# A change to a kernel

A Trainium2 kernel in raw Bass. Each change is traced through the code before it is run; then its result is given, and at the end why.

## The inputs

From the reference program:

~~~python
kernel_name = 'mk_adaln_ffn_d2_seqx_r8_19e266'
~~~

The reference program's inputs, by name, type and shape:

~~~text
x: float32 [16, 128, 128]
fside_BxSxS_0: float32 [16, 128, 128]
itok_B_18_1004: int32 [16]
itok_B_0_2: int32 [16]
L0_cond_Wq: float32 [128, 128]
L0_cond_bq: float32 [128]
L0_cond_Wk: float32 [128, 128]
L0_cond_bk: float32 [128]
L0_cond_Wv: float32 [128, 128]
L0_cond_bv: float32 [128]
L0_cond_Wo: float32 [128, 128]
L0_cond_bo: float32 [128]
L0_cond_b_prev: float32 [1, 1, 128]
L0_cond_b_self: float32 [1, 1, 128]
L0_ffn_gate_w: float32 [128, 24]
L0_ffn_gate_b: float32 [24]
L0_ffn_w1: float32 [24, 128, 512]
L0_ffn_b1: float32 [24, 512]
L0_ffn_w2: float32 [24, 512, 128]
L0_ffn_b2: float32 [24, 128]
L1_cond_W1: float32 [128, 32]
L1_cond_b1: float32 [32]
L1_cond_v: float32 [32]
L1_ffn_gate_w: float32 [8, 128]
L1_ffn_w_gate: float32 [8, 128, 176]
L1_ffn_w_up: float32 [8, 128, 176]
L1_ffn_w_down: float32 [8, 176, 128]
L1_ffn_sw_gate: float32 [128, 352]
L1_ffn_sw_up: float32 [128, 352]
L1_ffn_sw_down: float32 [352, 128]
~~~

## The kernel

This version passes the check below. Parts that the changes do not touch are left out, as marked.

~~~python
from contextlib import ExitStack
import concourse.bass as bass
from concourse import mybir
ALU = mybir.AluOpType
ACT = mybir.ActivationFunctionType
AX_X = mybir.AxisListType.X
F32 = mybir.dt.float32
BF16 = mybir.dt.bfloat16
I32 = mybir.dt.int32
U32 = mybir.dt.uint32
P = 128
B = 16
# ... lines 13 to 17 left out
E0, F0 = 24, 512
# ... lines 19 to 21 left out
RING = 4
# ... lines 23 to 28 left out
EXTRA_MAX = B * 2
EXTRA = EXTRA_MAX + 1
YROWS = B * P * 2 + 1
# ... lines 32 to 50 left out
def attention_moe_kernel(nc, a, out, xs0_dram, ys_dram, xs1_dram, ys1_dram):
    ctx = ExitStack()
    with ctx:
        def sb(name, shape, dt=F32):
            return ctx.enter_context(nc.sbuf_tensor(name, shape, dt))
        def bank(name):
            return ctx.enter_context(nc.psum_tensor(name, [P, 512], F32))
        def sem(name):
            return ctx.enter_context(nc.semaphore(name))
# ... lines 60 to 62 left out
        before = sb("before", [P, P], BF16)
# ... lines 64 to 127 left out
        y_token = sb("y_token", [P, 1])
        ws = [sb(f"ws{i}", [P, H]) for i in range(2)]
        ps = [sb(f"ps{i}", [P, NJ, P]) for i in range(2)]
        pT = [sb(f"pT{i}", [P, NJ * P]) for i in range(2)]
        den, rec = sb("den", [P, H]), sb("rec", [P, H])
        t1, t2 = sb("t1", [P, P]), sb("t2", [P, P])
        att = [sb(f"att{i}", [P, P]) for i in range(2)]
        attT = [sb(f"attT{i}", [P, P]) for i in range(2)]
        rows_all = sb("rows_all", [P, 2, B, RW])
        rows = [rows_all[:, k, :, :] for k in range(2)]
        lg = sb("lg", [P, E0])
        top8 = sb("top8", [P, 8])
        topi = sb("topi", [P, 8], U32)
        topf = sb("topf", [P, 2])
        picked = [sb(f"picked{i}", [P, E0], BF16) for i in range(2)]
        onehot = sb("onehot", [P, B, 2, E0])
        gap = sb("gap", [P, B])
        held = sb("held", [P, E0])
        rank = sb("rank", [P, E0])
        rsel = sb("rsel", [P, 2, E0])
        slotf = sb("slotf", [P, B, 2])
        slots = sb("slots", [P, B, 2], U32)
        gelu_warm = sb("gelu_warm", [P, 1])
        g1, g2, eg = sb("g1", [P, B]), sb("g2", [P, B]), sb("eg", [P, B])
        cnt, cnt4 = sb("cnt", [P, E0]), sb("cnt4", [P, E0])
        most4 = sb("most4", [P, 1])
        ntf = sb("ntf", [P, E0])
        nti = sb("nti", [P, E0], I32)
        incl = sb("incl", [P, E0])
        below, under = sb("below", [P, E0]), sb("under", [P, E0])
        ej, tj = sb("ej", [P, 1]), sb("tj", [P, 1])
        table = sb("table", [P, 2])
        pad_level = sb("pad_level", [P, 1])
        pow32 = sb("pow32", [1, RING])
        pow64 = sb("pow64", [1, RING])
        pow2048 = sb("pow2048", [1, 2])
        packed = sb("packed", [1, 2 * EXTRA_MAX])
        wordf = sb("wordf", [1, EXTRA_MAX // RING + EXTRA_MAX // 2])
        round_words = sb("round_words", [1, EXTRA_MAX // RING], I32)
        offset_words = sb("offset_words", [1, EXTRA_MAX // 2], I32)
        cnt_early, full, upto = (sb(n, [P, E0]) for n in ("cnt_early", "full", "upto"))
        turn_e, at_e, sel_e = (sb(n, [P, E0]) for n in ("turn_e", "at_e", "sel_e"))
        first_e, late_e = sb("first_e", [P, 1]), sb("late_e", [P, 1])
        packed_e = sb("packed_e", [1, E0])
        wordf_e = sb("wordf_e", [1, E0 // RING])
        order_words = sb("order_words", [1, E0 // RING], I32)
        of_ej, cj, over = sb("of_ej", [P, E0]), sb("cj", [P, 1]), sb("over", [P, 1])
        spread = sb("spread", [P, P], BF16)
# ... lines 176 to 182 stand in the diff
        w1 = [sb(f"w1_{r}", [P, F0 + C0]) for r in ring]
        w2_all = sb("w2_all", [P, E0, C0 * P])
        xT = [sb(f"xT{i}", [P, P]) for i in range(2)]
        hT = [sb(f"hT{i}", [P, C0, P]) for i in range(2)]
        yb = [sb(f"yb{r}", [P, P]) for r in ring]
        w2_r = [t[:, :, :].rearrange("p j k -> p (j k)") for t in ps] + [t[:, :] for t in pT]
        b2_r = [t[:, :] for t in att + attT]
        y12 = [qexp[0][:, 2 * BLK * i:2 * BLK * (i + 1), :].rearrange("p (b k) d -> p b k d", k=2) for i in range(2)]
        mix1, mix2, ms, pe_ = (qexp[1][:, BLK * i:BLK * (i + 1), :] for i in range(4))
        xr = [sb(f"xr{i}", [P, BLK, P]) for i in range(2)]
        yy = [qexp[i // 2][:, 2 * BLK * (i % 2):2 * BLK * (i % 2 + 1), :].rearrange("p (b k) d -> p b k d", k=2) for i in range(NB)]
        late = w2_all[:, :, :].rearrange("p e f -> p (e f)")
        part = lambda n, m=1: late[:, W * n:W * (n + m)]
        x2 = part(0, 4).rearrange("p (b d) -> p b d", b=B)
        x2T = [part(4), part(23)]
        th = sb("th", [A1, W])
        nm = sb("nm", [P, BLK])
        psum_ = sb("psum_", [P, BLK])
        sc_, rs_ = sb("sc_", [P, BLK]), sb("rs_", [P, BLK])
        pn = part(5).rearrange("p (b d) -> p b d", b=BLK)
        pnT = part(6)
        plT = [part(n) for n in (7, 8, 14, 15)]
        fill = sb("fill", [P, RW])
        l8 = sb("l8", [P, BLK, E1])
        ls10, e10 = (sb(n, [P, BLK, E1 + 2]) for n in ("ls10", "e10"))
        z8 = sb("z8", [P, BLK])
        top1 = sb("top1", [P, BLK, 8])
        topi1 = sb("topi1", [P, BLK, 8], U32)
        topf1 = sb("topf1", [P, BLK, 2])
        oh1 = sb("oh1", [P, BLK, 2, E1])
        pickb = sb("pickb", [P, BLK, E1], BF16)
        held1 = sb("held1", [P, NB + 1, E1])
        region1 = sb("region1", [P, E1])
        rank1 = sb("rank1", [P, BLK, E1])
        rsel1 = sb("rsel1", [P, BLK, 2, E1])
        placef1 = sb("placef1", [P, 2 * BLK])
        places1 = sb("places1", [P, B, 2], U32)
        s8, r8 = sb("s8", [P, BLK]), sb("r8", [P, BLK])
        gs1 = sb("gs1", [P, BLK, 2])
        nti1 = sb("nti1", [P, NB, E1], I32)
        ntf1 = sb("ntf1", [P, NB, E1])
        under_level = sb("under_level", [P, LEVELS1, E1])
        at_level, past1, under1 = (sb(n, [P, LEVELS1]) for n in ("at_level", "past1", "under1"))
        lev1, base1, turn1 = (sb(n, [P, 1]) for n in ("lev1", "base1", "turn1"))
        alive1, prefix1, sel1 = (sb(n, [P, E1]) for n in ("alive1", "prefix1", "sel1"))
        table1 = sb("table1", [P, 2])
        most1 = sb("most1", [P, NB - 1])
        upto1 = sb("upto1", [P, NB - 1, E1])
# ... lines 231 to 240 left out
        sg = [part(9 + i) for i in range(2)]
        hsh = [part(11 + c) for c in range(NS1)]
        xt1 = [late[:, 16 * W + RW * r:16 * W + RW * (r + 1)] for r in range(RING1)]
        yb1 = [late[:, 16 * W + RW * RING1 + P * r:16 * W + RW * RING1 + P * (r + 1)] for r in range(RING1)]
        xT1 = [part(22)[:, P * i:P * (i + 1)] for i in range(2)]
        ht1 = [spare[:, 1024 + 256 * i:1280 + 256 * i] for i in range(2)]
        hT1 = [spare[:, 1536 + 256 * i:1792 + 256 * i] for i in range(2)]
        sg1 = [spare[:, 2048 + 256 * i:2048 + 256 * i + F1] for i in range(2)]
        w_att = sem("w_att")
        w_rest = sem("w_rest")
        w_l1 = sem("w_l1")
        pool_const = sem("pool_const")
        dve_const = sem("dve_const")
        cb_in_ps = sem("cb_in_ps")
        cb_ready = sem("cb_ready")
        wog_ready = sem("wog_ready")
        s_in = [sem(f"s_in{i}") for i in range(2)]
        t_in_ps = sem("t_in_ps")
        a_in_ps = sem("a_in_ps")
        qb_ready = sem("qb_ready")
        t1_ready = sem("t1_ready")
        mid_in_ps = sem("mid_in_ps")
        mid_read = sem("mid_read")
        z_in_ps = sem("z_in_ps")
        kqv_in_ps = sem("kqv_in_ps")
        kT_ready = sem("kT_ready")
        kA_ready = sem("kA_ready")
        rows_masked = sem("rows_masked")
        prod_ready = sem("prod_ready")
        qexp_pool = sem("qexp_pool")
        v_ready = sem("v_ready")
        shift_ready = sem("shift_ready")
        ws_ready = sem("ws_ready")
        top_ready = sem("top_ready")
        oT_ready = sem("oT_ready")
        v_zeroed = sem("v_zeroed")
        kexp_ready = sem("kexp_ready")
        exp_done = sem("exp_done")
        pT_in_ps = sem("pT_in_ps")
        pT_ready = sem("pT_ready")
        pv_done = sem("pv_done")
        att_ready = sem("att_ready")
        att_in_ps = sem("att_in_ps")
        attT_ready = sem("attT_ready")
        q_in_ps = sem("q_in_ps")
        a_ready = sem("a_ready")
        picks_ready = sem("picks_ready")
        slots_ready = sem("slots_ready")
        slots_cast = sem("slots_cast")
# ... lines 290 to 296 stand in the diff
        chain_o = sem("chain_o")
        firsts_filled = sem("firsts_filled")
        lg_ready = sem("lg_ready")
        xa_ready = sem("xa_ready")
        chain_q = sem("chain_q")
        chain_n = sem("chain_n")
        chain_m = sem("chain_m")
        chain_l = sem("chain_l")
# ... lines 305 to 311 stand in the diff
        table_in_ps = sem("table_in_ps")
        plan_ready = sem("plan_ready")
        gap_exp = sem("gap_exp")
        biases_in = sem("biases_in")
        w2_in = sem("w2_in")
        tile_in = [sem(f"tile_in{r}") for r in ring]
        xT_in_ps = sem("xT_in_ps")
        xT_ready = sem("xT_ready")
        hid_in_ps = sem("hid_in_ps")
        gelu_done = sem("gelu_done")
        y_ready = sem("y_ready")
        weights_kept = sem("weights_kept")
        y_out = [sem(f"y_out{r}") for r in ring]
        y12_in = [sem(f"y12_in{i}") for i in range(2)]
        xr_in = [sem(f"xr_in{i}") for i in range(2)]
        x2_ready = sem("x2_ready")
        x2T_in_ps = sem("x2T_in_ps")
        x2T_ready = sem("x2T_ready")
        th_in_ps = sem("th_in_ps")
        th_done = sem("th_done")
        bend_in_ps = sem("bend_in_ps")
        bend_ready = sem("bend_ready")
        pool_exp = sem("pool_exp")
        pn_ready = sem("pn_ready")
        pn_in_ps = sem("pn_in_ps")
        pnT_ready = sem("pnT_ready")
        pl_in_ps = sem("pl_in_ps")
        plT_ready = sem("plT_ready")
        ro_in_ps = sem("ro_in_ps")
        ro_ready = sem("ro_ready")
        lg1_in_ps = sem("lg1_in_ps")
        ls_ready = sem("ls_ready")
        e_done = sem("e_done")
        picks1_ready = sem("picks1_ready")
        rank1_in_ps = sem("rank1_in_ps")
        places_ready = sem("places_ready")
        gates1_ready = sem("gates1_ready")
        gu_in_ps = sem("gu_in_ps")
        silu_done = sem("silu_done")
        hsh_ready = sem("hsh_ready")
        out_acc = sem("out_acc")
        shared_in = sem("shared_in")
        filled = sem("filled")
        ht1_zero = sem("ht1_zero")
        rows_sent = sem("rows_sent")
        plan1_ready = sem("plan1_ready")
        xt1_in = [sem(f"xt1_in{r}") for r in range(RING1)]
        xT1_in_ps = sem("xT1_in_ps")
        xT1_ready = sem("xT1_ready")
        gu1_in_ps = sem("gu1_in_ps")
        silu1_done = sem("silu1_done")
        ht1_ready = sem("ht1_ready")
        hT1_in_ps = sem("hT1_in_ps")
        hT1_ready = sem("hT1_ready")
        y1_in_ps = sem("y1_in_ps")
        yb1_ready = sem("yb1_ready")
        y1_sent = [sem(f"y1_sent{r}") for r in range(RING1)]
        yy_in = [sem(f"yy_in{k}") for k in range(NB)]
        ob_ready = sem("ob_ready")
        ob_out = sem("ob_out")
        table1_ready = sem("table1_ready")
        table1_in_ps = sem("table1_in_ps")
        bounds1_ready = sem("bounds1_ready")
        psT = banks[0:2]
        psA = banks[2:4]
        psY, psZ, psX, psO = banks[4:8]
        VW = DH + 1
        ps_ks, ps_k = psY[:, 0:P], psY[:, P:2 * P]
        ps_self = psY[:, 2 * P:2 * P + H]
        ps_rank, ps_tot = (psY[:, 2 * P + H + E0 * k:2 * P + H + E0 * (k + 1)] for k in range(2))
        ps_a = psY[:, 2 * P + H + 2 * E0:3 * P + H + 3 * E0]
        ps_order = psY[0:1, 3 * P + H + 3 * E0:3 * P + H + 4 * E0]
        ps_wog, ps_lb = (ps_a[:, E0 * n:E0 * (n + 1)] for n in range(2))
        ps_v1 = psZ[:, 0:H * VW].rearrange("p (h c) -> p h c", c=VW)
        ps_q = psZ[:, H * VW:H * VW + P]
        ps_att = psZ[:, H * VW + P:H * VW + 2 * P]
        ps_vs = [psX[:, n * P:(n + 1) * P] for n in range(2)]
        ps_o = psX[:, 2 * P:4 * P]
        ps_chain, ps_rows = banks[4:6], banks[6:8]
        ps_gate, ps_up = (banks[0], banks[2]), (banks[1], banks[3])
        def place(g, t):
            return 2 * NG * (g // 2) + 2 * t + g % 2
        FIRST_CONSTS = 7
        CONSTS = 17
        ALL_CONSTS = CONSTS + 32
        KEYS_MASKED, HEADS_MASKED = 3, 6
        STEPS = B + 6
        LOADS = 6
        def active(i, lag):
            return 0 <= i - lag < B
# ... lines 402 to 409 stand in the diff
            return eng.value_load(round_words[0:1, bass.ds(n, 1)], min_val=0, max_val=32 ** RING - 1)
        def of_round(word, r):
            return clamped((word // 32 ** r) % 32, E0 - 1)
        def order_word(eng, n):
            return eng.value_load(order_words[0:1, n:n + 1], min_val=0, max_val=64 ** RING - 1)
        def of_order(word, r):
            return clamped((word // 64 ** r) % 32, E0 - 1)
        block = ctx.enter_context(nc.Block())
        @block.sync
        def _(sp):
            def load(i):
                atleast(sp, mid_in_ps, i - 1)
                sp.dma_start(xfT[i % 2][:, :], a["xfT"][i]).then_inc(s_in[i % 2], 16)
            load(0)
            sp.dma_start(first_w[:, :], a["first_w"]).then_inc(w_att, 16)
            sp.dma_start(ints[:, :], a["ints"]).then_inc(w_att, 16)
            load(1)
            sp.dma_start(wog[:, 0:P], a["L0_cond_Wo"]).then_inc(w_rest, 16)
            sp.dma_start(rest_w[:, :], a["rest_w"]).then_inc(w_rest, 16)
            sp.wait_ge(pool_const, CONSTS)
            xs0_m = xs0_dram.rearrange("(m p) d -> m p d", p=P)
            sp.dma_start(xs0_dram.rearrange("(e m p) d -> m p e d", p=P, m=RUNS0)[0], fill[:, :].unsqueeze(1).broadcast_to([P, E0, RW])).then_inc(firsts_filled, 16)
            for i in range(2, LOADS):
                load(i)
            sp.dma_start(second_w[:, :], a["second_w"]).then_inc(w_l1, 16)
            sp.dma_start(wgu1[:, :, :], a["wgu1"].rearrange("d (e f) -> d e f", e=E1)).then_inc(w_l1, 16)
            sp.dma_start(wda1[:, :, :], a["L1_ffn_w_down"].rearrange("e f d -> f e d")[0:P]).then_inc(w_l1, 16)
            sp.dma_start(wdb1[:, :, :], a["wdb1"].rearrange("f (e d) -> f e d", e=E1)).then_inc(w_l1, 16)
            sp.dma_start(wsd[:, :, :], a["wsd"].rearrange("f (c d) -> f c d", c=NS1)).then_inc(w_l1, 16)
            def keep_w2(e):
                for k in range(e, e + 2):
                    sp.dma_start(w2_all[:, k, :], a["L0_ffn_w2"][k]).then_inc(w2_in, 16)
            for i in range(4, LOADS):
                keep_w2(2 * (i - 4))
            sp.dma_start(b2_all, a["L0_ffn_b2"].unsqueeze(0).broadcast_to([P, E0, P])).then_inc(biases_in, 16)
            sp.wait_ge(pool_const, ALL_CONSTS)
            xs1_t = xs1_dram.rearrange("(g m p) d -> g p m d", p=P, m=FILL_TILES)
            for i in range(LOADS, B):
                load(i)
                keep_w2(2 * (i - 4))
                sp.dma_start(xs1_t[i - LOADS], fill[:, :].unsqueeze(1).broadcast_to([P, FILL_TILES, RW])).then_inc(filled, 16)
            w1_d = a["L0_ffn_w1"]
            def load_xr(k):
                sp.dma_start(xr[k % 2][:, :, :], a["x"][BLK * k:BLK * (k + 1)].rearrange("b t d -> t b d")).then_inc(xr_in[k % 2], 16)
            def load_y12(k):
                sp.dma_start(y12[k % 2], ys_dram[1:YROWS, :].rearrange("(b t k) d -> t b k d", t=P, k=2)[:, BLK * k:BLK * (k + 1), :, :]).then_inc(y12_in[k % 2], 16)
            def load_w1(r, e):
                sp.dma_start(w1[r][:, :], w1_d[bass.ds(e, 1)].rearrange("o d f -> (o d) f")).then_inc(tile_in[r], 16)
# ... lines 458 to 464 left out
            for n in range(E0 // RING):
                if n > 0:
                    word = order_word(sp, n)
                for r in ring:
                    j, e = RING * n + r, of_order(word, r)
                    late = (word // (64 ** r * 32)) % 2
                    if n > 0:
                        sp.wait_ge(xT_ready, j - RING + 1)
                    sp.wait_ge(lists_full, late + 1)
                    sp.dma_start(xt[r][:, :], xs0_m[bass.ds(e * RUNS0, 1)].rearrange("o p d -> (o p) d")).then_inc(xt_in[r], 16)
# ... lines 475 to 481 left out
            with sp.Fori(0, nr) as n:
                experts = round_word(sp, n)
                offsets = [sp.value_load(offset_words[0:1, bass.ds(2 * n + h, 1)], min_val=0, max_val=2048 ** 2 - 1) for h in range(2)]
                for r in ring:
# ... lines 486 to 488 left out
                    sp.wait_ge(xT_ready, E0 - RING + 1 + j)
                    sp.dma_start(xt[r][:, :], xs0_dram[bass.ds(e * REGION0 + row, P), :]).then_inc(xt_in[r], 16)
                    sp.wait_ge(gelu_done, C0 * (E0 - RING + 1 + j))
                    load_w1(r, e)
            sp.wait_ge(xT_ready, E0 - RING + 1 + RING * nr)
            sp.dma_start(xt[0][:, :], xs0_m[0]).then_inc(xt_in[0], 16)
            for r in ring:
                sp.wait_ge(y_out[r], whole)
            load_y12(0)
            for r in ring:
                sp.wait_ge(y_out[r], 16 * (E0 // RING) + 16 * nr)
# ... lines 500 to 508 left out
            for j in range(TILES1):
# ... lines 510 to 515 left out
                sp.dma_start(xt1[r][:, :], xs1_j[bass.ds(m, 1)].rearrange("o p d -> (o p) d")).then_inc(xt1_in[r], 16)
# ... lines 517 to 533 left out
        def _(pool):
# ... lines 535 to 560 left out
            done(g.iota(fill[:, P:P + 1].bitcast(U32), pattern=[[0, 1]], base=YS1 + 1, channel_multiplier=1))
            assert steps[0] == CONSTS
            def second_layer_constants(i):
# ... lines 564 to 568 left out
                    done(g.memset(clozebias[:, :], 0.0))
                    done(select(clozebias[:, :], ALU.not_equal, [[-1, P]], 0, 1, -BIG))
                if i == 1:
                    for k in range(2):
                        done(g.iota(rows[k][:, :, P:P + 1].bitcast(U32), pattern=[[2 * P, B], [0, 1]], base=k + 1, channel_multiplier=2))
                    done(g.memset(rows_all[:, :, :, P + 1:P + 2], 0.0))
                    for t in range(RING):
                        done(g.memset(pow32[0:1, t:t + 1], float(32 ** t)))
                        done(g.memset(pow64[0:1, t:t + 1], float(64 ** t)))
                    done(g.memset(pow2048[0:1, 0:1], 1.0))
                    done(g.memset(pow2048[0:1, 1:2], 2048.0))
                    for t in range(8):
                        done(g.memset(pow8[0:1, t:t + 1], float(8 ** t)))
                    for t in range(3):
                        done(g.memset(pow256[0:1, t:t + 1], float(256 ** t)))
                    done(g.iota(region1[:, :], pattern=[[REGION, E1]], base=0, channel_multiplier=0, allow_small_or_imprecise_dtypes=True))
                    done(g.iota(held1[:, 0, :], pattern=[[REGION, E1]], base=0, channel_multiplier=0, allow_small_or_imprecise_dtypes=True))
                    assert steps[0] == ALL_CONSTS
            def expand(b):
                if b == 0:
                    pool.wait_ge(rows_masked, 1)
                    pool.wait_ge(chain_c, HEADS_MASKED)
                atleast(pool, a_in_ps, 4 * (b - 1))
                if b > 0:
                    pool.wait_ge(kA_ready, b + 1)
                    g.tensor_tensor(kexp[b % 2], kA[:, :].unsqueeze(1).broadcast_to([P, NG, P]),
                                    rowmask[:, :].unsqueeze(2).broadcast_to([P, NG, P]), ALU.mult).then_inc(kexp_ready, 1)
                pool.wait_ge(qb_ready, b + 1)
                g.tensor_tensor(qexp[b % 2][:, 0:NJ, :], qb[:, :].unsqueeze(1).broadcast_to([P, NJ, P]),
                                headmask[:, :].unsqueeze(2).broadcast_to([P, NJ, P]), ALU.mult).then_inc(qexp_pool, 1)
            def send_tokens(b):
                pool.wait_ge(slots_ready, b + 1)
                g.tensor_copy(slots[:, b, :], slotf[:, b, :]).then_inc(slots_cast, 1)
                pool.wait_ge(slots_cast, b + 1)
                pool.wait_ge(a_ready, b + 1)
                if b == 0:
                    pool.wait_ge(firsts_filled, 16)
                for k in range(2):
                    g.indirect_dma_start(xs0_dram, bass.IndirectOffsetOnAxis(ap=slots[:, b, k:k + 1], axis=0),
                                         rows[k][:, b, :], None).then_inc(scattered_early if b < EARLY else scattered_late, 16)
            pool.sem_inc(lists_full, 1)
            for i in range(1, STEPS + 1):
                if active(i, 7):
                    send_tokens(i - 7)
                if active(i, 1):
                    expand(i - 1)
                second_layer_constants(i - 1)
            pool.wait_ge(scattered_late, 32 * (B - EARLY))
            pool.sem_inc(lists_full, 1)
# ... lines 618 to 626 stand in the diff
                pool.wait_ge(y_ready, e + 1)
# ... lines 628 to 644 stand in the diff
                pool.wait_ge(gates1_ready, k + 1)
                for t in range(BLK):
                    b = BLK * k + t
                    for s in range(2):
                        g.indirect_dma_start(xs1_dram, bass.IndirectOffsetOnAxis(ap=places1[:, b, s:s + 1], axis=0),
                                             rows[s][:, b, :], None).then_inc(rows_sent, 16)
            add_residual(2)
            add_residual(3)
            for k in range(NB):
                send_rows(k)
            for j in range(TILES1):
                r = j % RING1
                pool.wait_ge(yb1_ready, j + 1)
                pool.wait_ge(xt1_in[r], 16 * (j // RING1 + 1))
                g.indirect_dma_start(ys1_dram, bass.IndirectOffsetOnAxis(ap=xt1[r][:, P:P + 1].bitcast(U32), axis=0),
                                     yb1[r][:, :], None, bounds_check=YS1, oob_is_err=False).then_inc(y1_sent[r], 16)
        @block.tensor
        def _(pe):
            pe.wait_ge(w_att, 16 * 2)
            pe.wait_ge(pool_const, FIRST_CONSTS)
            for n, (w, c) in enumerate(((wk, 0), (wk, 1), (wq, 1))):
                mm_ = pe.matmul(psY[:, n:n + 1], w, cols[:, c:c + 1], start=True, stop=True)
            mm_.then_inc(cb_in_ps, 1)
            def scores(b, g):
                if not 0 <= b < B:
                    return
                if g == 0:
                    pe.wait_ge(qexp_pool, b + 1)
                    pe.wait_ge(kexp_ready, b + 1)
                atleast(pe, exp_done, 4 * b + (g - 1))
                pe.matmul(psA[g % 2][:, :], qexp[b % 2][:, g, :], kexp[b % 2].rearrange("p g k -> p (g k)"), start=True, stop=True).then_inc(a_in_ps, 1)
            def turned_weights(b, g):
                if not 0 <= b < B:
                    return
                pe.wait_ge(exp_done, 4 * b + (g + 1))
                atleast(pe, pT_ready, 4 * b + (g - 1))
                for j in range(NJ):
                    m = pe.transpose(psT[g % 2][:, j * P:(j + 1) * P], ps[g % 2][:, j, :], ident[:, :])
                m.then_inc(pT_in_ps, 1)
            def weighted_values(b, g):
                if not 0 <= b < B:
                    return
                pe.wait_ge(pT_ready, 4 * b + (g + 1))
                if g == 0:
                    pe.wait_ge(v_ready, b + 1)
                    atleast(pe, oT_ready, b)
                a, o = g // 2, g % 2
                for t in range(NG):
                    at = 32 * place(g, t) - 16 * o
                    m = pe.matmul(psO[32 * t:32 * (t + 1), a * P:(a + 1) * P], v_flat[b % 3][:, at:at + 32],
# ... lines 695 to 697 left out
            for i in range(1, STEPS):
# ... lines 699 to 765 left out
                elif active(i, 3):
# ... lines 767 to 784 left out
            def up(j, r, n, first):
                pe.wait_ge(tile_in[r], 16 * (n + 1))
                pe.wait_ge(xT_ready, j + 1)
# ... lines 788 to 796 left out
            def w2_ordered(j):
                e = of_order(words0[j // RING], j % RING)
                return lambda c: w2_all[:, bass.ds(e, 1), c * P:(c + 1) * P].rearrange("p o d -> p (o d)")
            def down_extra(j, r):
                pe.wait_ge(weights_kept, 2 * j + 3)
# ... lines 802 to 804 left out
            for j in range(E0):
# ... lines 806 to 811 left out
                if j == TABLE_TILE:
                    pe.wait_ge(table_ready, 1)
                    pe.wait_ge(y_ready, TABLE_TILE - 1)
# ... lines 815 to 819 left out
                if j > 0:
                    if j >= 3:
                        pe.wait_ge(y_ready, j - 2)
                    down(j - 1, (j - 1) % RING, w2_ordered(j - 1))
            nr = pe.value_load(rounds[0:1, 0:1], min_val=EXTRA_MIN // RING, max_val=EXTRA_MAX // RING)
            first_extra = E0 // RING
            def extra(j, r, n):
                up(E0 + j, r, n + first_extra, False)
                transpose_tile(E0 + 1 + j, (r + 1) % RING, n + first_extra + (r + 1) // RING)
                pe.wait_ge(y_ready, E0 - 2 + j)
# ... lines 830 to 839 left out
            pe.wait_ge(y_ready, E0 - 2 + nr * RING)
# ... lines 841 to 908 left out
            pe.wait_ge(y_ready, E0 + nr * RING)
# ... lines 910 to 970 left out
            def up1(j):
# ... lines 972 to 975 left out
                pe.matmul(banks[2 + j % 2][:, 0:2 * F1], xT1[j % 2][:, :], wgu1[:, bass.ds(e, 1), :].rearrange("p o f -> p (o f)"),
# ... lines 977 to 984 left out
            def down1(j):
# ... lines 986 to 990 left out
                pe.matmul(y, hT1[j % 2][:, 0:P], wda1[:, bass.ds(e, 1), :].rearrange("p o d -> p (o d)"), start=True, stop=False)
                pe.matmul(y, hT1[j % 2][:, P:2 * P], wdb1[:, bass.ds(e, 1), :].rearrange("p o d -> p (o d)"), start=False, stop=True).then_inc(y1_in_ps, 1)
# ... lines 993 to 1005 left out
        def _(act):
# ... lines 1007 to 1009 left out
            def weights(b, g):
# ... lines 1011 to 1014 left out
                for t in range(NG):
                    h = place(g, t)
# ... lines 1017 to 1173 left out
        def _(dve):
# ... lines 1175 to 1349 left out
                if i == EARLY + 5:
                    find_order()
                if 2 * i < B:
                    valid_keys(2 * i)
                    cc.join()
                if 2 * i == B:
                    types_constants()
                if i == 1:
                    dve.wait_ge(pool_const, CONSTS)
            ct = Chain(chain_t, 60)
            ct.start(0)
            cr.start(B - 1)
            cr.k = 3
            cr.join()
            def plan(piece):
                if piece == 0:
                    ct.link(v.tensor_tensor(cnt[:, :], held[:, :], region_of[:, :], ALU.subtract))
                    ct.link(v.tensor_scalar(nti[:, :], cnt[:, :], -1.0, None, ALU.add))
                    ct.link(v.tensor_scalar(nti[:, :], nti[:, :], 7, None, ALU.arith_shift_right))
                    ct.link(v.tensor_scalar(ntf[:, :], nti[:, :], 0.0, None, ALU.max))
                    ct.add(v.tensor_tensor_scan(incl[:, :], ones_e[:, :], ntf[:, :], 0.0, ALU.mult, ALU.add))
                if piece == 1:
                    ct.join()
                    ct.link(v.tensor_scalar(below[:, :], incl[:, :], iota_p[:, 0:1], None, ALU.is_le))
                    ct.add(v.tensor_reduce(ej[:, :], below[:, :], AX_X, ALU.add))
                    ct.link(v.tensor_tensor(under[:, :], below[:, :], incl[:, :], ALU.mult))
                    ct.add(v.tensor_reduce(tj[:, :], under[:, :], AX_X, ALU.max))
                if piece == 2:
                    ct.join()
                    ct.add(v.scalar_tensor_tensor(out=of_ej[:, :], in0=iota_e[:, :], scalar=ej[:, 0:1], in1=cnt[:, :], op0=ALU.is_equal, op1=ALU.mult))
                    ct.link(v.scalar_tensor_tensor(out=tj[:, :], in0=iota_p[:, :], scalar=1.0, in1=tj[:, :], op0=ALU.add, op1=ALU.subtract))
                    ct.add(v.tensor_reduce(cj[:, :], of_ej[:, :], AX_X, ALU.add))
                    ct.add(v.tensor_scalar(table[:, 0:1], ej[:, :], float(E0 - 1), None, ALU.min))
                    ct.add(v.tensor_scalar(tj[:, :], tj[:, :], float(P), None, ALU.mult))
                if piece == 3:
                    ct.join()
                    ct.link(v.scalar_tensor_tensor(out=over[:, :], in0=tj[:, :], scalar=float(P), in1=cj[:, :], op0=ALU.add, op1=ALU.subtract))
                    ct.link(v.tensor_scalar(over[:, :], over[:, :], 0.0, float(P), ALU.max, ALU.min))
                    ct.add(v.tensor_scalar(spread[:, :], ident[:, :], over[:, 0:1], None, ALU.mult))
                    ct.link(v.tensor_tensor(tj[:, :], tj[:, :], over[:, :], ALU.subtract))
                    ct.add(v.tensor_scalar(pad_level[:, :], ej[:, :], float(E0), float((B - 1) * P), ALU.is_lt, ALU.mult))
                    ct.join()
                    ct.link(v.tensor_tensor(table[:, 1:2], tj[:, :], pad_level[:, :], ALU.min))
                    ct.add(v.tensor_scalar(table[:, 1:2], table[:, 1:2], 0.0, None, ALU.max))
                    ct.join()
                    v.engine_nop().then_inc(table_ready, 1)
            def take_xT(j, r, n, known):
                dve.wait_ge(xt_in[r], 16 * (n + 1))
                place = xt[r][:, P:P + 1].bitcast(U32)
# ... lines 1399 to 1407 stand in the diff
                v.tensor_copy(xT[r % 2][:, :], banks[5 - r % 2][:, 0:P]).then_inc(xT_ready, 1)
            def take_y(j, r, n, b2):
                dve.wait_ge(t_in_ps, j + 1)
                atleast(dve, y_out[r], 16 * n)
                v.tensor_tensor(yb[r][:, :], banks[6 + r % 2][:, 0:P], b2, ALU.add).then_inc(y_ready, 1)
            def b2_ordered(j):
                e = of_order(words0[j // RING], j % RING)
                return b2_all[:, bass.ds(e, 1), :].rearrange("p o d -> p (o d)")
            def read_table():
                dve.wait_ge(table_in_ps, 1)
                cc.join()
                ct.add(v.tensor_scalar(masks[:, :], banks[7][:, 2 * P:2 * P + EXTRA], iota_p[:, 0:1], DROP, ALU.is_gt, ALU.mult))
                ct.add(v.tensor_tensor(packed[:, 0:EXTRA_MAX].rearrange("p (n r) -> p n r", r=RING), banks[7][0:1, 0:EXTRA_MAX].rearrange("p (n r) -> p n r", r=RING),
                                       pow32[:, :].unsqueeze(1).broadcast_to([1, EXTRA_MAX // RING, RING]), ALU.mult))
                ct.link(v.tensor_tensor(packed[:, EXTRA_MAX:].rearrange("p (n r) -> p n r", r=2), banks[7][0:1, P:P + EXTRA_MAX].rearrange("p (n r) -> p n r", r=2),
                                        pow2048[:, :].unsqueeze(1).broadcast_to([1, EXTRA_MAX // 2, 2]), ALU.mult))
                ct.add(v.tensor_reduce(wordf[:, 0:EXTRA_MAX // RING], packed[:, 0:EXTRA_MAX].rearrange("p (n r) -> p n r", r=RING), AX_X, ALU.add))
                ct.link(v.tensor_reduce(wordf[:, EXTRA_MAX // RING:], packed[:, EXTRA_MAX:].rearrange("p (n r) -> p n r", r=2), AX_X, ALU.add))
                ct.add(v.tensor_copy(round_words[:, :], wordf[:, 0:EXTRA_MAX // RING]))
                ct.add(v.tensor_copy(offset_words[:, :], wordf[:, EXTRA_MAX // RING:]))
                ct.link(v.tensor_reduce(most4[:, :], cnt4[:, :], AX_X, ALU.max))
                ct.add(v.tensor_scalar(nti[:, 0:1], incl[:, E0 - 1:E0], float(RING - 1), None, ALU.add))
                ct.link(v.tensor_scalar(most4[:, :], most4[:, :], float(P), 16.0, ALU.is_gt, ALU.mult))
                ct.link(v.tensor_scalar(rounds[:, 0:1], nti[:, 0:1], 2, None, ALU.arith_shift_right))
                ct.link(v.tensor_copy(rounds_f[:, 0:1], rounds[:, 0:1]))
                ct.link(v.tensor_tensor(rounds_f[:, 1:2], rounds_f[:, 0:1], most4[:, :], ALU.mult))
                ct.link(v.tensor_scalar(rounds[:, 1:2], rounds_f[:, 1:2], 16.0 * E0 / RING, None, ALU.add))
                v.engine_nop().then_inc(plan_ready, 1)
            def gates():
                dve.wait_ge(gap_exp, 1)
                ct.link(v.tensor_scalar(g1[:, :], eg[:, :], 1.0, None, ALU.add))
                ct.link(v.reciprocal(g1[:, :], g1[:, :]))
                ct.link(v.tensor_tensor(g2[:, :], g1[:, :], eg[:, :], ALU.mult))
            across = lambda t: t[:, :].unsqueeze(1).broadcast_to([P, BLK, P])
            along = lambda t, k: t[:, BLK * k:BLK * (k + 1)].unsqueeze(2).broadcast_to([P, BLK, P])
            cb = Chain(chain_b, 5 * NB + 1)
            def pool_bias(n):
                k, stage = n // 5, n % 5
                t, m = poolbias[:, BLK * k:BLK * (k + 1), :], term[:, BLK * k:BLK * (k + 1), :]
                cb.join()
                if stage == 0:
                    cb.add(v.tensor_tensor(t, across(prebias), along(is_pre, k), ALU.mult))
                if stage == 1:
                    cb.add(v.tensor_tensor(m, across(postbias), along(is_post, k), ALU.mult))
                if stage == 3:
                    cb.add(v.tensor_tensor(m, across(clozebias), along(is_cloze, k), ALU.mult))
                if stage in (2, 4):
                    cb.add(v.tensor_tensor(t, t, m, ALU.add))
            dve.wait_ge(biases_in, 16)
            dve.wait_ge(pool_const, ALL_CONSTS)
            words0 = []
            take_xT(0, 0, 0, True)
            for j in range(E0):
                take_xT(j + 1, (j + 1) % RING, (j + 1) // RING, True)
                if j % RING == 0:
                    words0.append(order_word(dve, j // RING))
                if j == TABLE_TILE:
                    read_table()
                if j == TABLE_TILE + 1:
                    gates()
                if j > 0:
                    take_y(j - 1, (j - 1) % RING, (j - 1) // RING, b2_ordered(j - 1))
                if j < 4:
                    plan(j)
                else:
                    pool_bias(j - 4)
# ... lines 1474 to 1479 stand in the diff
                v.tensor_copy(w2_r[r], w2_all[:, bass.ds(e, 1), :].rearrange("p o f -> p (o f)")).then_inc(weights_kept, 1)
                v.tensor_copy(b2_r[r], b2_all[:, bass.ds(e, 1), :].rearrange("p o d -> p (o d)")).then_inc(weights_kept, 1)
            def extra_y(n, r):
                dve.wait_ge(weights_kept, 2 * (RING * n + r + 2))
                take_y(E0 + RING * n + r, r, n + first_extra, b2_r[r])
            dve.sem_inc(weights_kept, 2)
            extra_xT(0, 0)
            word = dve.value_load(round_words[0:1, 0:1], min_val=0, max_val=32 ** RING - 1)
            keep_weights(word, 0)
            take_y(E0 - 1, (E0 - 1) % RING, (E0 - 1) // RING, b2_ordered(E0 - 1))
            for r in range(1, RING):
                extra_xT(0, r)
                keep_weights(word, r)
                extra_y(0, r - 1)
            with dve.Fori(1, nr) as n:
                extra_xT(n, 0)
                word = round_word(dve, n)
                keep_weights(word, 0)
                extra_y(n - 1, RING - 1)
                for r in range(1, RING):
                    extra_xT(n, r)
                    keep_weights(word, r)
                    extra_y(n, r - 1)
            extra_y(nr - 1, RING - 1)
            cx = Chain(chain_x, 1000)
            def mixing(k):
                blk = slice(BLK * k, BLK * (k + 1))
                dve.wait_ge(y12_in[k % 2], 16 * (k // 2 + 1))
                dve.wait_ge(xa_ready, k + 1)
                for t in range(BLK):
                    b = BLK * k + t
                    cx.add(v.scalar_tensor_tensor(out=mix1[:, t, :], in0=y12[k % 2][:, t, 0, :], scalar=g1[:, b:b + 1], in1=xr[k % 2][:, t, :],
                                                  op0=ALU.mult, op1=ALU.add))
                cx.join()
                for t in range(BLK):
                    b = BLK * k + t
                    m = v.scalar_tensor_tensor(out=x2[:, b, :], in0=y12[k % 2][:, t, 1, :], scalar=g2[:, b:b + 1], in1=mix1[:, t, :],
                                               op0=ALU.mult, op1=ALU.add)
                m.then_inc(x2_ready, 1)
            def bend(k):
                dve.wait_ge(bend_in_ps, k + 1)
                if k >= 1:
                    dve.wait_ge(pool_exp, k)
                blk = slice(BLK * k, BLK * (k + 1))
                cx.link(v.tensor_tensor(ms[:, :, :], ps_chain[k % 2][:, :].rearrange("p (b l) -> p b l", b=BLK), poolbias[:, blk, :], ALU.add))
                v.tensor_reduce(nm[:, :], ms[:, :, :], AX_X, ALU.max, negate=True).then_inc(bend_ready, 1)
            def weigh(k):
                dve.wait_ge(pool_exp, k + 1)
                if k >= 1:
                    dve.wait_ge(pn_in_ps, k)
                blk = slice(BLK * k, BLK * (k + 1))
                cx.link(v.tensor_tensor(sc_[:, :], psum_[:, :], count[:, blk], ALU.mult))
                cx.link(v.reciprocal(rs_[:, :], sc_[:, :]))
                v.tensor_tensor(pn[:, :, :], pe_[:, :, :], rs_[:, :].unsqueeze(2).broadcast_to([P, BLK, P]), ALU.mult).then_inc(pn_ready, 1)
            def choose(k):
# ... lines 1535 to 1709 left out
def kernel(**inputs):
# ... lines 1711 to 1744 left out
    ys = nc.dram_tensor("layer0_outputs", (YROWS, P), F32, kind="Internal").ap()
# ... lines 1746 to 1750 left out
~~~

## The check

Each version is built for the chip and then run in the instruction-level simulator with its race detector on. The run must end, and the outputs must be finite and agree with the reference within bounds. A version can fail by a data race, a semaphore race, a deadlock, NaN or inf, wrong values, a read of memory that it has not written, or a refusal by the build. The simulator fills memory that was never written with NaN and refuses most reads of bytes that still belong to an earlier tile. The race detector takes semaphore waits and drains, with what follows from them, as order. Queue order serves between TensorE's matmuls and transposes, except in the row-tile case below; on another engine it does not order a compute instruction's write after an earlier compute instruction's read, whatever the distance. It also counts as data races, when nothing orders them, two engines on one PSUM bank and 32-partition quadrant, reads included; two matmuls from different row tiles of one tiling mode into one bank and quadrant; and two Pool instructions in which different Q7 cores both read or both write the same 16 partitions, the cores being counted from each operand's start partition. A wait on an engine's compute instruction covers its earlier compute instructions. Most reads of SBUF or PSUM bytes last written under another tensor's name are refused, padding included.

## Change 1, to the kernel above

~~~diff
--- before.py
+++ after.py
@@ -176,7 +176,7 @@
         masks = sb("masks", [P, EXTRA], U32)
         rounds_f = sb("rounds_f", [P, 2])
         rounds = sb("rounds", [P, 2], I32)
-        idx = sb("idx", [P, E0 + EXTRA], U32)
+        idx = sb("idx", [P, E0], U32)
         row_r = [sb(f"row_r{r}", [P, 1], U32) for r in range(RING)]
         ring = range(RING)
         xt = [sb(f"xt{r}", [P, RW]) for r in ring]
@@ -290,7 +290,7 @@
         scattered_early = sem("scattered_early")
         scattered_late = sem("scattered_late")
         lists_full = sem("lists_full")
-        copied = sem("copied")
+        rows_used = sem("rows_used")
         xt_in = [sem(f"xt_in{r}") for r in range(RING)]
         order_found = sem("order_found")
         order_ready = sem("order_ready")
@@ -305,7 +305,6 @@
         chain_r = sem("chain_r")
         chain_t = sem("chain_t")
         chain_c = sem("chain_c")
-        carried = sem("carried")
         chain_x = sem("chain_x")
         chain_b = sem("chain_b")
         table_ready = sem("table_ready")
@@ -402,8 +401,6 @@
         def atleast(eng, s, v):
             if v > 0:
                 eng.wait_ge(s, v)
-        def carry(eng):
-            eng.sem_inc(carried, 1)
         def clamped(value, most):
             return nc.s_assert_within(value, 0, most, skip_runtime_bounds_check_because="the table's entries are clamped to this on the chip")
         def round_word(eng, n):
@@ -618,9 +615,9 @@
             def add_residual(k):
                 pool.wait_ge(xr_in[k % 2], 16 * (k // 2 + 1))
                 g.tensor_tensor(xr[k % 2][:, :, :], xr[k % 2][:, :, :], rows[0][:, BLK * k:BLK * (k + 1), 0:P], ALU.add).then_inc(xa_ready, 1)
-            def send_results(at, r):
+            def send_results(at, r, used=None):
                 g.indirect_dma_start(ys_dram, bass.IndirectOffsetOnAxis(ap=at, axis=0), yb[r][:, :], None,
-                                     bounds_check=YROWS - 1, oob_is_err=False).then_inc(y_out[r], 16)
+                                     bounds_check=YROWS - 1, oob_is_err=False, engine_sem=used).then_inc(y_out[r], 16)
             add_residual(0)
             add_residual(1)
             for e in range(E0):
@@ -628,17 +625,10 @@
                 send_results(idx[:, e:e + 1], e % RING)
             pool.wait_ge(plan_ready, 1)
             nr = pool.value_load(rounds[0:1, 0:1], min_val=EXTRA_MIN // RING, max_val=EXTRA_MAX // RING)
-            g.tensor_copy(row_r[0][:, :], idx[:, E0:E0 + 1]).then_inc(copied, 1)
             with pool.Fori(0, nr) as n:
                 for r in ring:
-                    j = RING * n + r
-                    pool.wait_ge(y_ready, E0 + 1 + j)
-                    pool.wait_ge(copied, j + 1)
-                    carry(pool)
-                    send_results(row_r[r][:, 0:1], r)
-                    q = (r + 1) % RING
-                    pool.wait_ge(y_out[q], 16 * (E0 // RING + n + (r + 1) // RING))
-                    g.tensor_copy(row_r[q][:, :], idx[:, bass.ds(j + E0 + 1, 1)]).then_inc(copied, 1)
+                    pool.wait_ge(y_ready, E0 + 1 + RING * n + r)
+                    send_results(row_r[r][:, 0:1], r, rows_used)
             def send_rows(k):
                 pool.wait_ge(ro_ready, k + 1)
                 pool.wait_ge(places_ready, k + 1)
@@ -1399,9 +1389,9 @@
                 if known and j < E0:
                     v.tensor_copy(idx[:, j:j + 1], place)
                 elif known:
-                    v.tensor_tensor(idx[:, j:j + 1], place, masks[:, j - E0:j - E0 + 1], ALU.bitwise_or)
+                    v.tensor_tensor(row_r[r][:, :], place, masks[:, j - E0:j - E0 + 1], ALU.bitwise_or)
                 else:
-                    v.tensor_tensor(idx[:, bass.ds(j, 1)], place, masks[:, bass.ds(j - E0, 1)], ALU.bitwise_or)
+                    v.tensor_tensor(row_r[r][:, :], place, masks[:, bass.ds(j - E0, 1)], ALU.bitwise_or)
                 dve.wait_ge(xT_in_ps, j + 1)
                 if not known or j >= 2:
                     dve.wait_ge(hid_in_ps, C0 * (j - 1))
@@ -1474,6 +1464,10 @@
             nr = dve.value_load(rounds[0:1, 0:1], min_val=EXTRA_MIN // RING, max_val=EXTRA_MAX // RING)
             first_extra = E0 // RING
             def extra_xT(n, r):
+                if r == RING - 1:
+                    dve.wait_ge(rows_used, RING * n + 1)
+                elif not isinstance(n, int):
+                    dve.wait_ge(rows_used, RING * (n - 1) + r + 2)
                 take_xT(E0 + 1 + RING * n + r, (r + 1) % RING, n + first_extra + (r + 1) // RING, False)
             def keep_weights(word, r):
                 e = of_round(word, r)
~~~

### Trace

1. The diff, hunk by hunk.
- Hunk 1: `idx` shrinks from [128, 57] to [128, 24] U32.
- Hunk 2: semaphore `copied` is replaced by `rows_used`.
- Hunks 3 and 4: semaphore `carried` and the helper `carry` go.
- Hunk 5: `send_results` gains `used`, passed as `engine_sem=used` to the indirect DMA.
- Hunk 6: the Pool loop loses its copies `idx` to `row_r`, the waits on `copied` and `y_out[q]`, and `carry(pool)`; it passes `rows_used`.
- Hunk 7: `take_xT` writes extra tiles' indices straight into `row_r[r]` on VectorE.
- Hunk 8: `extra_xT` gains waits on `rows_used`.

2. `idx` bounds. Writes remain only under `known and j < E0`, columns 0 to 23. Reads are `idx[:, e:e + 1]` for e in 0..23. All lie inside [128, 24]. SBUF use shrinks. `carry` is called in the printed code only in the removed Pool line; whether the left-out lines call it cannot be seen.

3. Operands. `row_r[r][:, :]` is [128, 1] U32 in SBUF, the same shape and dtype as the `idx` column it replaces; both inputs start at partition 0. The lines defining `engine_sem` are not printed, and the Trainium skill does not say what it does; from its use it raises `rows_used` once per send when Pool has finished with the offsets.

4. Who writes `row_r`, and which slot. Number the extra tiles t = j − 24. Tile 0 is written by `take_xT(24, 0, 6, True)` in the last trip of `for j in range(E0)`, into `row_r[0]`. `extra_xT(n, r)` handles t = 4n + r + 1 into slot (r+1) % 4 = t % 4. Pool send t = 4n + r reads `row_r[r]`, also slot t % 4. The last write is t = 4·nr into slot 0, which no send reads. Every slot is written under its own name before its first read.

5. Is the write ordered before Pool's read? Pool waits `y_ready >= 25 + t`. That count comes from `take_y(24 + t)`, issued in `extra_y`. On VectorE, tile 0's index is written in the static loop and `extra_y(0, 0)` comes later; tile 1 is written in `extra_xT(0, 0)`, consumed after `extra_y(0, 1)`; tile 4 in `extra_xT(0, 3)`, consumed after `extra_y(1, 0)`. The index write always precedes the `take_y` that increments, and a wait on an engine's compute instruction covers its earlier compute instructions. `pool.wait_ge(y_ready, E0 + 1 + RING * n + r)` closes this.

6. Is an overwrite ordered after the previous send's read? Writing tile t must follow send t − 4, which is `rows_used >= t − 3`.
- r = 3: t = 4n + 4, needs 4n + 1; the line waits `RING * n + 1`. n = 0: wait 1 before tile 4.
- r < 3, dynamic n: t = 4n + r + 1, needs 4n + r − 2; the line waits 4(n−1) + r + 2 = 4n + r − 2. n = 1: waits 2, 3, 4 before tiles 5, 6, 7, then 5 before tile 8.
- n = 0, r < 3 (an int): tiles 1 to 3 are first writes; in the printed code nothing touched `row_r[1..3]` before.
- Last trip: wait 4(nr−1) + 1 of a final total 4·nr.
The counts match exactly, provided the increment is 1. The first 24 sends pass `used=None` and add nothing. Whether the increment really follows the read of the offsets depends on the unprinted `engine_sem`; a GpSimd DMA has its descriptors generated on the Q7 cores, which is where the offsets are consumed.

7. Can the new waits deadlock? `extra_xT(0, 3)` waits for send 0, which needs `y_ready >= 25`, raised by `extra_y(0, 0)`, issued in trip r = 1, earlier on VectorE. `extra_xT(1, 0)` waits for send 1, which needs `extra_y(0, 1)` from trip r = 2. In general the write of tile t follows `take_y` of tile t − 3 and needs only send t − 4. Pool's loop waits on `y_ready` alone after `plan_ready`. No cycle forms through `rows_used`.

8. `rows_used` as a semaphore. It has one incrementer, Pool, in loop order, and each waited value belongs to one send. If the increments come from Pool's engine in order, no wait can be met by different increments.

9. Waits that left with the removed block: `copied >= j + 1`, and `y_out[q] >= 16 * (6 + n + (r + 1) // 4)`. The first only ordered Pool's own copy before its send; that copy is gone. The second made Pool wait for the earlier DMA on `y_out[q]` before issuing the next on that semaphore. Can two DMAs now be in flight on one `y_out[r]`? The Trainium skill, "DMA: Bandwidth & Descriptors", warns that two DMAs in flight on one semaphore let a wait pass early. `take_y` holds `atleast(dve, y_out[r], 16 * n)` before it increments `y_ready`: for t = 0, slot 0, it waits 96, all six earlier sends; for t = 4 it waits 112. Pool then waits that `y_ready` before the send that raises slot 0 to 112, and to 128. So each send on slot r is issued after the previous one landed, through VectorE. That line also guards `yb[r]`.

10. Other waiters on `y_out`. SP waits `whole` and then `16 * (E0 // RING) + 16 * nr`. `whole` is presumably `rounds[:, 1:2]`, either 96 or 96 + 16·nr; its definition is left out. The increments on `y_out` are the same in number and order, and each step of 16 is still separated by the VectorE wait of step 9. After the loop, Pool's last removed wait covered `y_out[0]` at its final value; the following `add_residual(2)` and `send_rows` touch `xr`, `rows` and `xs1_dram`, not `yb`, `row_r` or `ys_dram`, and carry their own waits. SP waits on all four final values before the rest of its stream.

11. `carry(pool)` was a `sem_inc` on `carried` between the waits and the DMA; no printed line waits on `carried`. It appears to have served as a carrier for a wait in front of the DMA, which then had two waits. Now the send has a single wait, as in the static loop `pool.wait_ge(y_ready, e + 1)` followed by `send_results`. How waits attach to a DMA that also carries `engine_sem` is not printed. In `extra_xT`, two consecutive waits (`rows_used`, `xt_in[r]`) precede the `tensor_tensor`; `extra_y` already stacks three waits before one instruction.

12. Neighbours on VectorE. Before the `row_r` write stand `take_y` and the weight copies, on other tensors; after it the `xT` copy from PSUM. No VectorE instruction reads `row_r`. Write after write on one slot, four tiles apart, is ordered by the chain write, `y_ready`, send, `rows_used`. Values are unchanged: `place | masks[:, t]` reaches send t as before, with t at most 32 inside `masks` [128, 33].

13. Weighing. No printed line shows a fault: slots, counts and order all close. The riskiest new access is VectorE's overwrite of `row_r[(r + 1) % 4]` against the earlier send's read of its offsets, closed by `dve.wait_ge(rows_used, ...)` with exact counts. The remaining risk lies in `engine_sem`: a refusal at build, or an increment that does not cover the offset read, giving a race. The forecast is a pass.

Verdict before the run: it passes the check (chance of passing: 70 in 100).

### Result

The version failed with a data race.

~~~text
RaceCondition: Single-core race (core 0)
WRITE(row_r0) without proper synchronization with prior op READ(row_r0) that updates y_out0 to 112, but this WRITE only waited on y_out0 >= 96.
Prior Instruction I-2101 :  PL DMACopy out=[dt.float32@layer0_outputs_set:[[128, 4097], [1, 128]]] in=[dt.float32@yb0_set:[[128, 128], [1, 128]], dt.uint32@row_r0_set:[[1, 128], [1, 1]], R[Pool_val_4096_2099]] queue=qPoolDynamic mode=Copy oob_is_err=False cce_op=AluOpType.bypass single_packet=False ant_dge_precooked=False  update:S[y_out0]+=16 update:S[rows_used]++1
Current Instruction I-10173 : DVE TensorTensor wait:S[xt_in0]>=128 out=[dt.uint32@row_r0_set:[[1, 128], [1, 1]]] in=[dt.uint32@xt0_set+128:[[130, 128], [1, 1]], dt.uint32@masks_set+4:[[33, 128], [1, 1]]] op=AluOpType.bitwise_or 
~~~

## Trying a fix

Step 13 named it: `rows_used` does not cover the offset read. In the message, tile 4's `row_r0` write follows send 0's read, which ends at `y_out0` 112; VectorE waited only for 96. Every slot needs `y_out` before `take_xT`; the `rows_used` signal can go.

~~~diff
--- before.py
+++ after.py
@@ -291,5 +291,4 @@
         scattered_late = sem("scattered_late")
         lists_full = sem("lists_full")
-        rows_used = sem("rows_used")
         xt_in = [sem(f"xt_in{r}") for r in range(RING)]
         order_found = sem("order_found")
@@ -616,7 +615,7 @@
                 pool.wait_ge(xr_in[k % 2], 16 * (k // 2 + 1))
                 g.tensor_tensor(xr[k % 2][:, :, :], xr[k % 2][:, :, :], rows[0][:, BLK * k:BLK * (k + 1), 0:P], ALU.add).then_inc(xa_ready, 1)
-            def send_results(at, r, used=None):
+            def send_results(at, r):
                 g.indirect_dma_start(ys_dram, bass.IndirectOffsetOnAxis(ap=at, axis=0), yb[r][:, :], None,
-                                     bounds_check=YROWS - 1, oob_is_err=False, engine_sem=used).then_inc(y_out[r], 16)
+                                     bounds_check=YROWS - 1, oob_is_err=False).then_inc(y_out[r], 16)
             add_residual(0)
             add_residual(1)
@@ -629,5 +628,5 @@
                 for r in ring:
                     pool.wait_ge(y_ready, E0 + 1 + RING * n + r)
-                    send_results(row_r[r][:, 0:1], r, rows_used)
+                    send_results(row_r[r][:, 0:1], r)
             def send_rows(k):
                 pool.wait_ge(ro_ready, k + 1)
@@ -1465,8 +1464,5 @@
             first_extra = E0 // RING
             def extra_xT(n, r):
-                if r == RING - 1:
-                    dve.wait_ge(rows_used, RING * n + 1)
-                elif not isinstance(n, int):
-                    dve.wait_ge(rows_used, RING * (n - 1) + r + 2)
+                dve.wait_ge(y_out[(r + 1) % RING], 16 * (n + first_extra + (r + 1) // RING))
                 take_xT(E0 + 1 + RING * n + r, (r + 1) % RING, n + first_extra + (r + 1) // RING, False)
             def keep_weights(word, r):
~~~

Tile t now waits for `y_out[t % 4]` at 96 + 16 * (t // 4), the completion of send t - 4; tile 4 gets 112. That send needs a `take_y` issued earlier on VectorE, so no cycle forms, and the next increment on the slot comes only after the wait. Direct writes to `row_r` and the smaller `idx` stay. The remaining risk is a second fault around the Pool waits that the change removed, which the printed lines do not show. Chance of passing: 88 in 100.

The patched version passed the check.

The run confirms the `y_out` wait as a cure in the simulator; the patched version was not run on a chip. Direct writes to `row_r` and the smaller `idx` stay. Given up is the early release through `rows_used`: a slot is refilled only once its send has landed. For tiles 1 to 3, which write their slots for the first time, the wait for 96 is more order than `row_r` needs. Tile 0 is an exception to the rule stated for tile t: `take_xT` writes it in the static loop, outside `extra_xT`, without this wait, and as the first write of `row_r[0]` it needs none. The hunks were not tested singly.

## Why change 1 failed

The rule comes from the message: the check takes an indirect DMA's read of its offsets as ended only at the DMA's full completion count, and it did not take the wait on `rows_used` in its place. The Trainium skill, "DMA: Bandwidth & Descriptors", says of the full count that the data has landed by then. Before the change, Pool's wait on `y_out[q]` stood before each refill of `row_r[q]` and supplied that count. Harm on a chip is unclear (not run): no printed line shows when the offsets are read or what `engine_sem` signals.

The trace in hindsight. Step 3 had already assumed that `rows_used` rises "when Pool has finished with the offsets", which no printed line supports. Step 6 found the right pair, its counts hold, and it rightly said that the order depends on the unprinted `engine_sem`, but it then let `rows_used` stand as order on the remark that the Q7 cores are "where the offsets are consumed". That descriptors are generated there is no proof of when the read ends. Step 13 kept this as a remaining risk, yet called the access "closed by `dve.wait_ge(rows_used, ...)`", and step 12 leaned on the same chain for write after write, a pair that the message does not report.

Step 9 took the removed `pool.wait_ge(y_out[q], ...)` only as waiting "before issuing the next on that semaphore", which is true but not all it did. It stood directly before `g.tensor_copy(row_r[q][:, :], ...)` and guarded that overwrite. Comparing its count for n = 0, r = 3 with VectorE's latest `y_out[0]` wait before `extra_xT(0, 3)` would have shown that no completion wait covered the new write. The patched version puts that wait on VectorE, before `take_xT`. The trace's other worry, a build refusal, did not occur.

To carry over. When the write of an indirect DMA's offset buffer moves, find what orders the overwrite after that DMA's full completion count, be it a wait on the writing engine or a chain through another engine. A removed wait is judged by everything after it that relied on its order, and a second semaphore of unknown meaning on the DMA does not replace it.
